# A change to a kernel

A Trainium2 kernel in Tile. Each change is traced through the code before it is run; then its result is given, and at the end why.

## The inputs

From the reference program:

~~~python
kernel_name = 'mk_xattn_ffn_d4_seqx_r4_9437e5'
~~~

The reference program's inputs, by name, type and shape:

~~~text
x: float32 [16, 256, 256]
ctx_1024: float32 [16, 256, 256]
mask_BxS2_ik0: int32 [16, 256]
L0_xattn_Wq: float32 [256, 256]
L0_xattn_Wk: float32 [256, 256]
L0_xattn_Wv: float32 [256, 256]
L0_ffn_Wg: float32 [8, 256]
L0_ffn_ln_scale: float32 [8, 256]
L0_ffn_ln_bias: float32 [8, 256]
L0_ffn_W1: float32 [8, 256, 64]
L0_ffn_b1: float32 [8, 64]
L0_ffn_W2: float32 [8, 64, 256]
L0_ffn_b2: float32 [8, 256]
L1_xattn_w_q: float32 [256, 256]
L1_xattn_w_kv: float32 [256, 512]
L1_xattn_w_proj: float32 [256, 256]
L1_xattn_b_proj: float32 [256]
L1_xattn_g_x: float32 [256]
L1_xattn_b_x: float32 [256]
L1_xattn_g_kv: float32 [256]
L1_xattn_b_kv: float32 [256]
L1_ffn_Wg: float32 [256, 16]
L1_ffn_W1: float32 [16, 256, 1024]
L1_ffn_A1: float32 [16, 256, 16]
L1_ffn_B1: float32 [16, 16, 1024]
L1_ffn_W2: float32 [16, 1024, 256]
L1_ffn_A2: float32 [16, 1024, 16]
L1_ffn_B2: float32 [16, 16, 256]
L2_xattn_Wq: float32 [256, 256]
L2_xattn_bq: float32 [256]
L2_xattn_Wk: float32 [256, 256]
L2_xattn_bk: float32 [256]
L2_xattn_Wv: float32 [256, 256]
L2_xattn_bv: float32 [256]
L2_xattn_Wo: float32 [256, 256]
L2_xattn_bo: float32 [256]
L2_ffn_ln1_w: float32 [256]
L2_ffn_c_attn_w: float32 [256, 768]
L2_ffn_c_proj_w: float32 [256, 256]
L2_ffn_ln2_w: float32 [256]
L2_ffn_router_w: float32 [256, 8]
L2_ffn_w1: float32 [256, 4096]
L2_ffn_w2: float32 [4096, 256]
L3_xattn_g1: float32 [256]
L3_xattn_b1: float32 [256]
L3_xattn_g2: float32 [256]
L3_xattn_b2: float32 [256]
L3_xattn_Wq: float32 [256, 512]
L3_xattn_Wkv: float32 [256, 1024]
L3_xattn_Wout: float32 [512, 256]
L3_xattn_bout: float32 [256]
L3_ffn_weight: float32 [256, 256]
L3_ffn_bias: float32 [256]
~~~

## The kernel

This version passes the check below. Parts that the changes do not touch are left out, as marked.

~~~python
from contextlib import ExitStack, contextmanager
import ml_dtypes
import numpy as np
import concourse.bass as bass
import concourse.tile as tile
from concourse import bass_isa, mybir
F32 = mybir.dt.float32
BF16 = mybir.dt.bfloat16
BF = ml_dtypes.bfloat16
I32 = mybir.dt.int32
U32 = mybir.dt.uint32
AF = mybir.ActivationFunctionType
# ... lines 13 to 16 left out
P = 128
B = 16
S = 256
D = 256
NI = S // P
NC = D // P
# ... lines 23 to 26 left out
CAUSAL_FILL = -1e30
FP8_MAX = 448.0
FAR = 2.0 ** 20
def bcast(ap, axis, n):
    ap = ap.unsqueeze(axis)
    shape = list(ap.shape)
    shape[axis] = n
    return ap.to_broadcast(shape)
FILL_ROW = 8
HN, HD = 8, 64
class Stack:
    def __init__(self, ctx, tc, aps):
        self.ctx, self.tc, self.nc, self.a = ctx, tc, tc.nc, aps
        pool = lambda name, bufs, **kw: ctx.enter_context(tc.tile_pool(name=name, bufs=bufs, **kw))
        self.keep = pool("keep", 1)
# ... lines 42 to 46 left out
        self.fetches, self.puts = [], []
    def name(self, what):
        self.uid += 1
        return f"{what}_{self.uid}"
    @contextmanager
    def psum(self, big, out, one):
        with ExitStack() as ctx:
            pool = lambda name, bufs: ctx.enter_context(
                self.tc.tile_pool(name=self.name(name), bufs=bufs, space=bass.MemoryType.PSUM)
            )
            self.ps_big, self.ps_o, self.ps_1 = pool("ps_big", big), pool("ps_o", out), pool("ps_1", one)
            yield
    def tile(self, pool, shape, tag, dtype=F32):
        return pool.tile(shape, dtype, tag=tag, name=self.name(tag))
    def constants(self):
        nc = self.nc
        self.ident = self.tile(self.keep, [P, P], "ident")
        nc.scalar.dma_start(self.ident, self.a["c_ident"])
        self.ones = self.tile(self.keep, [1, P], "ones")
        nc.vector.memset(self.ones, 1.0)
        self.mhalf = self.tile(self.keep, [P, NI], "mhalf")
        nc.gpsimd.memset(self.mhalf, -0.5)
        self.ident_b = self.loaded("c_ident_b", [P, P], BF16)
        self.sel = self.loaded("c_sel_max", [P, 2, P], BF16)
        self.causal = self.loaded("c_causal", [P, P], BF16)
        self.fill_ones = self.loaded("c_fill_ones", [P, P], BF16)
        self.odd = self.loaded("c_odd", [P, 1])
        self.fill_col = self.loaded("c_fill_col", [P, 1])
        self.sel_col = self.loaded("c_sel_col", [P, 2])
        self.vs = []
        for n in range(3):
            v = self.tile(self.keep, [P, NI, 16, 32], f"v{n}")
            nc.gpsimd.memset(v, 1.0)
            self.vs.append(v)
        self.negs = []
        for n in range(2):
            m = self.tile(self.keep, [P, NI, P], f"neg{n}", BF16)
            nc.vector.memset(m, 0.0)
            r = m.rearrange("p i (j r) -> p i j r", r=32)
            nc.vector.memset(r[:, :, :, FILL_ROW : FILL_ROW + 3], 1.0)
            self.negs.append(m)
        self.spot = self.tile(self.keep, [1, 1], "spot")
    def loaded(self, key, shape, dtype=F32):
        t = self.tile(self.keep, shape, key, dtype)
        self.nc.scalar.dma_start(t, self.a[key])
        return t
    def load_rows(self, first, behind):
        nc = self.nc
        for b in range(first, behind):
            t = self.tile(self.keep, [P, NI, D], f"x{b}")
            nc.sync.dma_start(t, self.a["x"][b].rearrange("(i p) d -> p i d", p=P))
            self.x.append(t)
    def context(self, pool, b):
        t = self.tile(pool, [P, NI, D], "ctx")
# ... lines 101 to 106 left out
    def row(self, pool, key, n=D):
# ... lines 108 to 110 left out
    def row_all(self, pool, key, n=D):
# ... lines 112 to 114 left out
    def matrix(self, pool, src, tag, n):
        t = self.tile(pool, [P, src.shape[0] // P, n], tag)
        self.nc.sync.dma_start(t, src.rearrange("(c p) n -> p c n", p=P))
        return t
    def mean_var(self, pool, src, tag):
        nc = self.nc
        st = self.tile(pool, [P, NI, nc.vector.BN_STATS_DIM], tag + "st")
        mv = self.tile(pool, [P, NI, nc.vector.BN_AGGR_DIM], tag + "mv")
        for i in range(NI):
            nc.vector.bn_stats(st[:, i, :], src[:, i, :])
            nc.vector.bn_aggr(mv[:, i, :], st[:, i, :])
        return mv
    def rstd(self, pool, mv, tag, twice=False):
# ... lines 128 to 130 left out
        if twice:
            nc.gpsimd.tensor_scalar(t, mv[:, :, 1], 1.0 + EPS, EPS * EPS, ALU.mult, ALU.add)
        else:
            nc.gpsimd.tensor_scalar(t, mv[:, :, 1], EPS, None, ALU.add)
        nc.gpsimd.tensor_tensor(r, t, self.mhalf, ALU.pow)
        return r
    def centred(self, pool, src, mv, r, tag):
        t = self.tile(pool, [P, NI, D], tag)
        for i in range(NI):
            self.nc.vector.tensor_scalar(
                t[:, i, :], src[:, i, :], mv[:, i, 0:1], r[:, i : i + 1], ALU.subtract, ALU.mult
            )
        return t
    def transposed(self, src, dst, scale=None, shift=None):
        nc = self.nc
        ps = self.tile(self.ps_1, [P, NC, S], "ps1")
        for c in range(NC):
            for i in range(NI):
                nc.tensor.transpose(
                    ps[:, c, i * P : (i + 1) * P], src[:, i, c * P : (c + 1) * P], self.ident
                )
        if scale is None:
            nc.scalar.copy(dst, ps)
            return
        for c in range(NC):
            nc.scalar.activation(
                dst[:, c, :], ps[:, c, :], AF.Identity,
                bias=0.0 if shift is None else shift[:, c : c + 1], scale=scale[:, c : c + 1],
            )
    def attention16(self, *, after=None, **how):
        nc, tc = self.nc, self.tc
        with ExitStack() as ctx:
            pool = lambda name, bufs: ctx.enter_context(
                tc.tile_pool(name=self.name(name), bufs=bufs, reuse_waits="tile")
            )
            self.att1, self.att, self.att3 = pool("a1", 1), pool("a2", 2), pool("a3", 3)
            self.pTs, self.att6 = pool("a4", 4), pool("a6", 6)
            ctx.enter_context(self.psum(2, 1, 3))
            own = how.get("own", False)
            with tc.manual_schedule(engines=ALL):
                work = [{"b": b} for b in range(B)]
                at = lambda b: work[b] if 0 <= b < B else None
                if not own:
                    for b in range(2):
                        work[b]["ctx"] = self.context(self.att, b)
                if self.ready:
                    self.ready.standing(self.att1)
                for it in range(-3, B + (2 if after else 1)):
                    if self.ready and 0 <= it + 4 < B:
                        self.fetches += self.ready.fetched(it + 4)
                    self.iteration(
                        at(it - 2), at(it - 1), at(it), at(it + 1), at(it + 2), at(it + 3), at(it + 4), after, how
                    )
                while self.puts:
                    self.puts.pop(0)()
        self.ready = None
    def iteration(self, wr, wo_, we, wm, wf, wn, wl, after, how):
        none = iter(())
        f = self.project(wf, **how) if wf else none
        n = self.norm(wn, **how) if wn else none
        r = wr["after"] if wr and after else none
        causal, masked = how.get("causal", False), how.get("masked", False)
        def step(*gs):
            for g in gs:
                next(g, None)
        for s in range(8):
            self.scores(we, wm, s, causal, masked, how["scale"])
# ... lines 198 to 249 stand in the diff
            if wm or wr:
                for jobs in [self.fetches or self.puts] + ([self.puts] if s in (1, 3) else []):
                    if jobs:
                        jobs.pop(0)()
        for go in self.fetches:
            go()
        self.fetches = []
    def norm(self, w, *, own=False, inner=False, q_twice=False, kv_norm=False, masked=False, o_add=None, **_):
        nc, two = self.nc, self.att
        b = w["b"]
        xs = self.x[b]
        if masked:
            w["raw"] = self.tile(self.att1, [P, S], "raw", I32)
            nc.sync.dma_start(w["raw"], self.a["mask_BxS2_ik0"][b].partition_broadcast(P))
        results = self.ready.combine(b) if self.ready else iter(())
        for _ in range(3):
            for _ in range(3):
                next(results, None)
            yield
        mv = self.mean_var(self.att6, xs, "x")
        r = self.rstd(two, mv, "x", q_twice)
        if inner:
            w["mv"], w["r"] = mv, self.rstd(self.att6, mv, "y")
        yield
        w["xn"] = self.centred(two, xs, mv, r, "xn")
        if o_add is not None:
            nc.gpsimd.tensor_tensor(xs, xs, bcast(o_add, 1, NI), ALU.add)
        cn = w.get("ctx")
        if kv_norm:
            cmv = self.mean_var(two, cn, "c")
            r = self.rstd(two, cmv, "c")
        yield
        if kv_norm:
            for i in range(NI):
                nc.vector.tensor_scalar(
                    cn[:, i, :], cn[:, i, :], cmv[:, i, 0:1], r[:, i : i + 1], ALU.subtract, ALU.mult
                )
        yield
    def project(self, w, *, wq, wk, wv, own=False, relu=False, q_scale=None, q_shift=None, kv_scale=None,
                kv_shift=None, q_add=None, k_add=None, v_add=None, masked=False, **_):
        nc, two, three = self.nc, self.att, self.att3
        b = w["b"]
        if masked:
# ... lines 293 to 298 stand in the diff
            self.transposed(w["ctx"], cT, kv_scale, kv_shift)
        yield
        q = self.tile(three, [P, 2, S], "q")
# ... lines 302 to 357 stand in the diff
        t, e, jj = s // 4, s // 2 % 2, s % 2
        rows = lambda j: slice(32 * j, 32 * j + (32 if e else 16))
        group = lambda j: slice(32 * j, 32 * j + 32)
        if we:
            pe = self.tile(self.ps_big, [P, 2, NI, S], "psb")
        if wm:
            pm = self.tile(self.ps_big, [P, 2, NI, S], "psb")
        for i in range(NI):
            at = slice(i * P, (i + 1) * P)
            for u in range(2):
                if we:
                    j = 2 * jj + u
                    q, k = we["q"][e], we["k"]
                    lo = i * P if causal else 0
                    nc.tensor.matmul(
                        pe[:, u, i, lo:S], k[rows(j), t, at], q[rows(j), t, lo:S], start=True, stop=False
                    )
                if wm:
                    j = 2 * (1 - jj) + u
                    q, k = wm["q"][e], wm["k"]
                    hi = (i + 1) * P if causal else S
                    nc.tensor.matmul(
                        pm[:, u, i, 0:hi], q[rows(j), t, at], k[rows(j), t, 0:hi], start=True,
                        stop=not (causal or masked),
                    )
                if we:
                    j = 2 * jj + u
                    sel = self.sel[:, e, :] if not masked else we["fill"][:, e, at]
                    nc.tensor.matmul(
                        pe[:, u, i, lo:S], sel[group(j)], we["negT"][t][group(j), lo:S], start=False, stop=True
                    )
                if wm and masked:
                    j = 2 * (1 - jj) + u
                    nc.tensor.matmul(
                        pm[:, u, i, :], self.fill_ones[group(j)], wm["fill"][group(j), 0, :],
# ... lines 393 to 400 stand in the diff
            if not causal:
                nc.scalar.activation(pT, pe, AF.Exp, scale=scale)
            else:
                for i in range(NI):
                    nc.scalar.activation(
                        pT[:, :, i, i * P : S], pe[:, :, i, i * P : S], AF.Exp, scale=scale
                    )
                    diag = pT[:, :, i, i * P : (i + 1) * P]
                    nc.gpsimd.affine_select(
                        out=diag, in_=diag, pattern=[[0, 2], [1, P]], base=0,
                        channel_multiplier=-1, compare_op=ALU.is_ge, fill=0.0,
                    )
        if wm:
            into = wm["max"][:, t, :, e, 2 * (1 - jj) : 2 * (1 - jj) + 2].rearrange("p i u -> p u i")
            if causal:
                for i in range(NI):
                    nc.vector.tensor_reduce(
                        into[:, :, i], pm[:, :, i, 0 : (i + 1) * P], AX.X, ALU.max, negate=True
                    )
            else:
                nc.vector.tensor_reduce(into, pm, AX.X, ALU.max, negate=True)
    def negated(self, w, t):
        nc = self.nc
        m = w["max"][:, t].rearrange("p i e j -> p i j e")
        rows = self.negs[t].rearrange("p i (j r) -> p i j r", r=32)
        left = m
        for n in range(3):
            into = rows[:, :, :, n : n + 6 : 3]
            nc.vector.tensor_copy(into, left)
            if n < 2:
                r = self.tile(self.att, [P, NI, 4, 2], "left")
                nc.vector.tensor_tensor(r, left, into, ALU.subtract)
                left = r
    def negated_turned(self, w, t):
        nc = self.nc
        ps = self.tile(self.ps_1, [P, S], "ps1", BF16)
        for i in range(NI):
            nc.tensor.transpose(ps[:, i * P : (i + 1) * P], self.negs[t][:, i, :], self.ident_b)
        negT = self.tile(self.att3, [P, S], f"negT{t}", BF16)
        nc.scalar.copy(negT, ps)
        w.setdefault("negT", {})[t] = negT
    def times_v(self, w, g, causal):
# ... lines 443 to 447 left out
        for i in range(NI):
            lo = i * P if causal else 0
# ... lines 450 to 455 left out
        if e == 1:
            uT = self.tile(self.att1, [P, 2, S], "uT")
            nc.scalar.copy(uT, po)
            w["uT", t] = uT
    def quotients(self, w, t):
        nc = self.nc
        if t == 0:
            w["o"] = self.tile(self.att1, [P, NI, D], "o")
        ps = self.tile(self.ps_1, [P, NI, 2, P], "ps1")
        for i in range(NI):
            for e in range(2):
                nc.tensor.transpose(ps[:, i, e, :], w["uT", t][:, e, i * P : (i + 1) * P], self.ident)
        ps = ps.rearrange("p i e (j r) -> p i (e j) r", r=32)
        inv = self.tile(self.small, [P, NI, 8], "inv")
        nc.vector.reciprocal(inv, ps[:, :, :, 16])
        o = w["o"].rearrange("p i (h d) -> p i h d", d=16)
        nc.vector.tensor_tensor(o[:, :, 8 * t : 8 * t + 8, :], ps[:, :, :, 0:16], bcast(inv, 3, 16), ALU.mult)
    def turned(self, w, *, wo=None, **_):
        if wo is None:
            self.nc.vector.tensor_tensor(self.x[w["b"]], self.x[w["b"]], w["o"], ALU.add)
            return
# ... lines 477 to 497 stand in the diff
        nc.gpsimd.tensor_copy(keep, raw)
        nc.gpsimd.tensor_scalar(keep, keep, 0.0, None, ALU.is_equal)
        fill = self.tile(self.att3, [P, 2, S], "fill", BF16)
        for e in range(2):
            nc.gpsimd.tensor_scalar(
                fill[:, e, :], keep, self.fill_col, self.sel_col[:, e : e + 1], ALU.mult, ALU.add
            )
        nc.gpsimd.tensor_scalar(keep, keep, -1.0, 1.0, ALU.mult, ALU.add)
        return keep, fill
    def weights16(self, name, out=True):
        keys = ("wq", "wk", "wv") + (("wo",) if out else ())
        return {k: self.matrix(self.aw, self.a[name + k], k, D) for k in keys}
    def attention64(self, *, after, **how):
        nc, tc = self.nc, self.tc
        with ExitStack() as ctx:
            pool = lambda name, bufs, **kw: ctx.enter_context(
                tc.tile_pool(name=self.name(name), bufs=bufs, reuse_waits="tile", **kw)
            )
            space = dict(space=bass.MemoryType.PSUM)
            self.att1, self.att, self.pTs = pool("a1", 1), pool("a2", 2), pool("a4", 4)
            self.ps_m, self.ps_t, self.ps_1 = pool("ps_m", 2, **space), pool("ps_t", 1, **space), pool("ps_1", 3, **space)
            self.left = iter(())
            with tc.manual_schedule(engines=ALL):
                work = [{"b": b, "P": {}, "PT": {}, "oT": None} for b in range(B)]
                at = lambda b: work[b] if 0 <= b < B else None
                for b in range(2):
                    work[b]["ctx"] = self.context(self.att, b)
                self.ready.standing(self.att1)
                for it in range(-2, B + 2):
                    if 0 <= it + 3 < B:
                        self.fetches += self.ready.fetched(it + 3)
                    self.turn64(at(it - 1), at(it), at(it + 1), at(it + 2), at(it + 3), after, how)
        self.ready = None
    def turn64(self, wo_, we, wf, wn, wl, after, how):
        none = iter(())
        f = self.project64(wf, **how) if wf else none
        n = self.norm64(wn, **how) if wn else none
        def step(*gs):
            for g in gs:
                next(g, None)
        for s in range(8):
            w, t = (wo_, s // 2 + 2) if s < 4 else (we, s // 2 - 2)
            if s % 2 == 0:
                if w:
# ... lines 542 to 555 stand in the diff
                    self.times_v64(w, t)
                if we:
                    self.exponentials64(we, 0)
                step(n)
                if wl and wl["b"] > 1:
                    wl["ctx"] = self.context(self.att, wl["b"])
            elif s == 2:
                step(f)
            elif s == 3:
                if we:
                    self.quotients64(we, 0)
                step(f)
                if w:
                    self.times_v64(w, t)
# ... lines 570 to 578 stand in the diff
                    self.times_v64(w, t)
                if wo_:
                    self.projected64(wo_, 0, **how)
                step(n)
            elif s == 6:
# ... lines 584 to 591 stand in the diff
                    self.times_v64(w, t)
                step(n, self.left)
                if we:
# ... lines 595 to 601 stand in the diff
        self.fetches = []
    def norm64(self, w, *, o_add, **_):
        nc, two = self.nc, self.att
        b = w["b"]
        xs, cn = self.x[b], w["ctx"]
        results = self.ready.combine(b)
        for _ in range(2):
            for _ in range(2):
                next(results, None)
            yield
        mv = self.mean_var(two, xs, "x")
        r = self.rstd(two, mv, "x", True)
        yield
        w["xn"] = self.centred(two, xs, mv, r, "xn")
        nc.gpsimd.tensor_tensor(xs, xs, bcast(o_add, 1, NI), ALU.add)
        cmv = self.mean_var(two, cn, "c")
        r = self.rstd(two, cmv, "c")
        yield
        for i in range(NI):
            nc.vector.tensor_scalar(
                cn[:, i, :], cn[:, i, :], cmv[:, i, 0:1], r[:, i : i + 1], ALU.subtract, ALU.mult
            )
        yield
    def project64(self, w, *, wq, wk, wv, scale, q_scale, q_shift, kv_scale, kv_shift, **_):
# ... lines 626 to 631 stand in the diff
            into = w[key] = self.tile(two, [P, 4, S], key)
            for t in range(0, 4, 2):
                ps = self.tile(self.ps_1, [P, 2, S], "ps1")
                for u in range(2):
                    for c in range(NC):
                        nc.tensor.matmul(
                            ps[:, u, :], m[:, c, (t + u) * P : (t + u + 1) * P], src[:, c, :],
                            start=c == 0, stop=c == NC - 1,
                        )
                if key == "q":
                    nc.scalar.mul(into[:, t : t + 2, :], ps, scale)
                else:
                    nc.scalar.copy(into[:, t : t + 2, :], ps)
                yield
        v = w["v"] = self.tile(two, [P, NI, HN * HD], "v")
        for i in range(NI):
            ps = self.tile(self.ps_1, [P, HN * HD], "ps1")
            for c in range(NC):
                nc.tensor.matmul(ps, cT[:, c, i * P : (i + 1) * P], wv[:, c, :], start=c == 0, stop=c == NC - 1)
            nc.scalar.copy(v[:, i, :], ps)
        w["sum"], w["neg"] = self.tile(two, [P, 4, 2, NI], "sum"), self.tile(two, [P, 4, 2, NI], "neg")
        yield
    def scores64(self, w, t):
        q, k = w["q"], w["k"]
        pm = w["pm"] = self.tile(self.ps_m, [P, 2, NI, S], "psm")
        for i in range(NI):
            for u in range(2):
                rows = slice(HD * u, HD * u + HD)
                self.nc.tensor.matmul(
                    pm[:, u, i, :], q[rows, t, i * P : (i + 1) * P], k[rows, t, :], start=True, stop=True
                )
    def largest64(self, w, t):
        self.nc.vector.tensor_reduce(w["neg"][:, t], w["pm"], AX.X, ALU.max, negate=True)
        w["pm", t] = w["pm"]
    def exponentials64(self, w, t):
        p, pm = self.tile(self.pTs, [P, 2, NI, S], "P"), w.pop(("pm", t))
        w["P"][t] = p
        for u in range(2):
            for i in range(NI):
                self.nc.scalar.activation(
                    p[:, u, i, :], pm[:, u, i, :], AF.Exp, bias=w["neg"][:, t, u, i : i + 1],
                    accum_out=w["sum"][:, t, u, i : i + 1],
                )
    def quotients64(self, w, t):
        nc = self.nc
        inv = self.tile(self.small, [P, 2, NI], "inv")
        nc.vector.reciprocal(inv, w["sum"][:, t])
        p = w["P"][t]
        nc.gpsimd.tensor_tensor(p, p, bcast(inv, 3, S), ALU.mult)
    def turned64(self, w, t, u):
        nc, p = self.nc, w["P"][t]
        if u == 0:
            w["PT"][t] = self.tile(self.att, [P, 2, NI, S], "PT")
        ps = self.tile(self.ps_t, [P, NI, S], "pst")
        for kt in range(NI):
            for i in range(NI):
                nc.tensor.transpose(ps[:, kt, i * P : (i + 1) * P], p[:, u, i, kt * P : (kt + 1) * P], self.ident)
        nc.vector.tensor_copy(w["PT"][t][:, u], ps)
    def times_v64(self, w, t):
        nc = self.nc
        pT = w["PT"].pop(t)
        if t == 0:
            w["oT"] = self.tile(self.att, [P, 4, S], "oT")
        po = self.tile(self.ps_1, [P, S], "ps1")
# ... lines 696 to 701 left out
        nc.scalar.copy(w["oT"][:, t, :], po)
    def projected64(self, w, i, *, wo, **_):
        nc, xs = self.nc, self.x[w["b"]][:, i, :]
        ps = self.tile(self.ps_1, [P, D], "ps1")
        for c in range(4):
            nc.tensor.matmul(ps, w["oT"][:, c, i * P : (i + 1) * P], wo[:, c, :], start=c == 0, stop=c == 3)
        nc.vector.tensor_tensor(xs, ps, xs, ALU.add)
    def weights64(self, pool):
        return {k: self.tile(pool, [P, 4 if k == "wo" else NC, D if k == "wo" else HN * HD], k) for k in ("wq", "wk", "wv", "wo")}
# ... lines 711 to 714 left out
    def layer0(self):
        nc, tc, a = self.nc, self.tc, self.a
        with ExitStack() as ctx:
            own = ctx.enter_context(tc.tile_pool(name="l0", bufs=1))
# ... lines 719 to 734 left out
                ps = self.tile(self.ps_1, [1, 512], "ps1")
# ... lines 736 to 742 left out
            def after(b, rows):
                mv = self.mean_var(self.att, rows, "i")
                rs = self.rstd(self.att, mv, "i", True)
                yield
                xn = self.centred(self.att, rows, mv, rs, "rn")
                yield
                yield from r.route(self.att, b, xn)
            with tc.tile_pool(name="l0w", bufs=1) as one:
# ... lines 751 to 756 left out
    def layer1(self):
        nc, tc, a = self.nc, self.tc, self.a
        with ExitStack() as ctx:
            own = ctx.enter_context(tc.tile_pool(name="l1", bufs=1))
# ... lines 761 to 769 left out
            def low_rank(e, half):
                at = slice(half * 512, half * 512 + 512)
                def first():
# ... lines 773 to 775 left out
                    for c in range(NC):
                        ps = self.tile(self.ps_1, [P, 512], "ps1")
                        nc.tensor.matmul(ps, a1[:, c * P : (c + 1) * P], b1, start=True, stop=True)
                        into = r.w1[:, e, c, at]
                        nc.vector.tensor_tensor(into, ps, into, ALU.add)
                def second():
# ... lines 782 to 784 left out
                    for f in range(0, 4, 2):
                        ps = self.tile(self.ps_1, [P, 2, D], "ps1")
                        for u in range(2):
                            nc.tensor.matmul(ps[:, u, :], a2[:, (f + u) * P : (f + u + 1) * P], b2, start=True, stop=True)
                        into = r.w2[:, e, 4 * half + f : 4 * half + f + 2, :]
                        nc.vector.tensor_tensor(into, ps, into, ALU.add)
                return first, second
            def after(b, rows):
                mv = self.mean_var(self.att, rows, "i")
                rs = self.rstd(self.att, mv, "i")
                yield
                xn = self.centred(self.att, rows, mv, rs, "rn")
                yield
                yield from r.route(self.att, b, xn)
            self.chores += [r.constants, *(load(e) for e in range(4))]
            self.chores += [go for e in range(4) for half in range(2) for go in low_rank(e, half)]
            self.attention16(
                scale=0.25, q_twice=True, q_scale=col("L1_gx"), q_shift=col("L1_bx"), kv_norm=True,
# ... lines 803 to 807 left out
    def layer2_attention(self):
        w = self.next_weights
        with self.tc.tile_pool(name="l2a", bufs=1) as own:
            self.attention16(
                scale=0.25, q_add=self.column(own, "L2_bq", 2), k_add=self.column(own, "L2_bk", 2),
                v_add=self.row_all(own, "L2_bv"), o_add=self.row_all(own, "L2_bo"), **w,
            )
    def layer2_ffn(self, loads):
        nc, tc, a = self.nc, self.tc, self.a
        with ExitStack() as ctx:
            own = ctx.enter_context(tc.tile_pool(name="l2", bufs=1))
# ... lines 819 to 823 left out
            def load(e):
                def go():
                    at = slice(e * 512, e * 512 + 512)
# ... lines 827 to 830 left out
            def after(b, rows):
                mv = self.mean_var(self.att, rows, "i")
                rs = self.rstd(self.att, mv, "i")
                yield
                xn = self.centred(self.att, rows, mv, rs, "rn")
                nc.gpsimd.tensor_tensor(self.x[b], self.x[b], rows, ALU.add)
                yield
                yield from r.route(self.att, b, xn)
# ... lines 839 to 842 left out
    def layer3_attention(self, w):
        nc, a = self.nc, self.a
        with self.tc.tile_pool(name="l3", bufs=1) as own:
            col = lambda key: self.column(own, key, 2)
            def after(b, rows):
                mv = self.mean_var(self.att, rows, "i")
                rs = self.rstd(self.att, mv, "i")
                yield
                xn = self.centred(self.att, rows, mv, rs, "rn")
                yield
                xnT = self.xnT[:, b]
                self.transposed(xn, xnT)
                yield
                nc.vector.tensor_reduce(
                    self.x_maxes[:, b : b + 1], xnT, AX.XY, ALU.max, apply_absolute_value=True
                )
                yield
            self.attention64(
                after=after, scale=0.125, q_scale=col("L3_g1"), q_shift=col("L3_b1"), kv_scale=col("L3_g2"),
# ... lines 862 to 885 left out
    def layer3(self, out, w):
        nc, tc = self.nc, self.tc
        with ExitStack() as ctx:
# ... lines 889 to 891 left out
            wt, bias = self.tile(one, [P, NC, D], "w"), self.tile(one, [P, D], "L3_bias")
            wq = self.tile(one, [P, NC, D], "wq8", BF16)
# ... lines 894 to 904 left out
            two = pool("q2", 2)
            ps_1 = ctx.enter_context(tc.tile_pool(name="psq", bufs=4, space=bass.MemoryType.PSUM))
# ... lines 907 to 926 left out
    def run(self, out):
# ... lines 928 to 934 left out
        with self.tc.tile_pool(name="l3w", bufs=1) as pool:
# ... lines 936 to 938 left out
class Routed:
    rows = B * S
    region = rows + P
    most = 132
    def __init__(self, stack, pool, *, e, k, run, hidden, gate, tag, scale=None):
        self.s, self.nc = stack, stack.nc
        self.e, self.k, self.run, self.hidden, self.scale = e, k, run, hidden, scale
# ... lines 946 to 948 left out
        self.tiles = self.rows * k * run // e // P + (run - 1 if self.by_choice else 0)
        self.all_tiles = self.tiles if self.by_choice else self.rows * min(k, run) // P + run - 1
        tile = lambda shape, name, dtype=F32: s.tile(pool, shape, name, dtype)
        keep = lambda shape, name, dtype=F32: s.tile(s.keep, shape, name + tag, dtype)
# ... lines 953 to 961 left out
        def load(key, shape, dtype=F32, part=None):
            t = self.c[key] = tile(shape, key, dtype)
            src = s.a[f"{key}_{tag}"] if f"{key}_{tag}" in s.a else s.a[key]
# ... lines 965 to 972 left out
        self.next = tile([P, run], "next")
# ... lines 974 to 980 left out
        self.group, self.scatters = "scatters" + tag, []
        self.bound = run * self.region - 1
    def constants(self):
        for t, src in self.todo:
            self.nc.sync.dma_start(t, src)
        self.nc.vector.tensor_copy(self.next, self.c["c_base"])
    def clear(self, pool):
        z = self.s.tile(pool, [P, 4, D], "zeros")
        into = self.s.results.rearrange("(p r) d -> p r d", p=P)
# ... lines 990 to 996 left out
    def route(self, pool, b, xn):
# ... lines 998 to 1000 left out
        xT = s.tile(s.att1, [P, NC, S], "rT")
        s.transposed(xn, xT, self.scale)
        yield
        lg = s.tile(s.ps_1, [P, NI, e], "ps1")
# ... lines 1005 to 1035 left out
        ps = s.tile(s.ps_1, [P, 3, run], "ps1")
# ... lines 1037 to 1086 left out
    def ends(self, pool):
# ... lines 1088 to 1090 left out
        rows, whole = tile([P, run], "rows"), tile([P, run], "whole", I32)
# ... lines 1092 to 1096 left out
        sums, end = tile([P, run, run], "sums"), tile([P, run], "end")
# ... lines 1098 to 1101 left out
        step = tile([P, run], "step")
# ... lines 1103 to 1109 left out
        expert, before, most = tile("expert"), tile("before"), tile("most")
# ... lines 1111 to 1125 left out
    def indices(self, pool, rows, n, end):
# ... lines 1127 to 1129 left out
        shift, edge, more = tile([P, run], "shift"), tile([P, run], "edge"), tile([P, run], "more")
# ... lines 1131 to 1153 left out
        at = tile(list(pos.shape), "at")
# ... lines 1155 to 1159 left out
    def experts(self, func):
# ... lines 1161 to 1169 left out
        with ExitStack() as ctx:
            pool = lambda name, bufs, **kw: ctx.enter_context(tc.tile_pool(name=s.name(name), bufs=bufs, **kw))
            one, two, four, eight = pool("r1", 1), pool("r2", 2), pool("r4", 4), pool("r8", 8)
            ps = pool("rps", 2, space=bass.MemoryType.PSUM)
            rows, n, end, last, step = self.ends(one)
# ... lines 1175 to 1177 left out
            both = s.tile(one, [P, 2], "both")
# ... lines 1179 to 1197 left out
            def registers(t):
                if t % 8 == 0:
                    at = slice(t, min(t + 8, P))
                    _, r = nc.values_load_multi_w_load_instructions(
# ... lines 1202 to 1204 left out
                    _, p = nc.values_load_multi_w_load_instructions(
# ... lines 1206 to 1216 left out
            def turned(x):
                pt = s.tile(ps, [P, NC, P], "psx")
                for c in range(NC):
                    nc.tensor.transpose(pt[:, c, :], x[:, c * P : (c + 1) * P], s.ident)
                xT = s.tile(four, [P, NC, P], "exT")
                if self.scale is None:
                    nc.vector.tensor_copy(xT, pt)
                else:
                    nc.vector.tensor_tensor(xT, pt, bcast(self.scale, 2, P), ALU.mult)
                return xT
# ... lines 1227 to 1260 left out
            def result(into, place, hT):
# ... lines 1262 to 1271 left out
                nc.scalar.dma_start(self.results[into, :], y)
            with tc.manual_schedule(engines={eng.PE}):
                ahead, many = 6, self.tiles
                x, xT, h = {}, {}, {}
# ... lines 1276 to 1278 left out
                for t in range(2):
                    xT[t] = turned(x.pop(t))
                h[0] = hiddens(places[0], xT.pop(0))
                for t in range(many):
# ... lines 1283 to 1286 left out
                    if t + 1 < many:
                        h[t + 1] = hiddens(places[t + 1], xT.pop(t + 1))
                    if t + 2 < many:
                        xT[t + 2] = turned(x.pop(t + 2))
# ... lines 1291 to 1295 left out
            with tc.If(more > many):
                left = self.all_tiles - many
                no = s.tile(one, [1, left], "no")
                nc.sync.dma_start(no, a["c_tile_no"][:, many : many + left])
                done = s.tile(one, [1, left, run], "rdone")
                nc.vector.tensor_tensor(done, bcast(no, 2, run), bcast(end[0:1], 1, left), ALU.is_ge)
                first, expert = self.table(one, "r", done, [1, left], no, n, last, step)
                late = s.tile(one, [1, 2, left], "late", I32)
                nc.vector.tensor_copy(late[:, 0, :], first)
                nc.vector.tensor_scalar(late[:, 1, :], expert, float(unit), None, ALU.mult)
                with tc.For_i(0, left, 1) as t:
                    start = nc.values_load(late[:, 0, bass.ds(t, 1)], engines=[eng.SP], max_val=far, **limits)
                    place = nc.values_load(late[:, 1, bass.ds(t, 1)], engines=[eng.PE], max_val=most, **limits)
                    hT = hiddens_turned(0, hiddens(place, turned(load(start))))
                    result(bass.ds((t + many) * P, P), place, hT)
            s.ready = self
    def standing(self, pool):
        self.turns = []
        for u in range(2):
            y = self.s.tile(pool, [P, NI, self.slots, D], f"fetched{u}")
# ... lines 1316 to 1328 left out
    def combine(self, b):
        nc, y, xs = self.nc, self.turns[b % 2], self.s.x[b]
        if self.k == 1:
            yield nc.vector.tensor_tensor(xs, y[:, :, 0, :], xs, ALU.add)
            return
        for i in range(NI):
            for j in range(self.slots):
                yield nc.vector.scalar_tensor_tensor(
                    xs[:, i, :], y[:, i, j, :], self.gates[:, NI * b + i, j : j + 1], xs[:, i, :],
                    ALU.mult, ALU.add,
                )
def split(w):
    w = w.reshape(*w.shape[:-1], 2, 2, 4, 16)
    return np.swapaxes(w, -3, -2).reshape(*w.shape[:-4], 256)
def columns(v):
    return np.ascontiguousarray(v.reshape(-1, P).T)
def laid_out(i):
    i = {k: np.asarray(v) for k, v in i.items()}
    a = {k: i[k] for k in ("x", "ctx_1024", "mask_BxS2_ik0")}
    place = np.arange(P) % 32
    a["c_ident"] = np.eye(P, dtype=np.float32)
    a["c_ident_b"] = a["c_ident"].astype(BF)
    a["c_odd"] = (place >= 16).astype(np.float32)[:, None]
    a["c_sel_col"] = np.stack([(place // 3 == e).astype(np.float32) for e in range(2)], 1)
    a["c_sel_max"] = np.repeat(a["c_sel_col"][:, :, None], P, 2).astype(BF)
    is_fill = (place >= FILL_ROW) & (place < FILL_ROW + 3)
    a["c_fill_ones"] = np.repeat(is_fill[:, None], P, 1).astype(BF)
    fill, col = 4.0 * MASK_FILL, np.zeros(P, np.float32)
    for n in range(3):
        part = float(np.float32(fill).astype(BF))
        col[place == FILL_ROW + n] = part
        fill -= part
    a["c_fill_col"] = col[:, None]
    above = np.arange(P)[None, :] > np.arange(P)[:, None]
    a["c_causal"] = np.where(above, CAUSAL_FILL, 0.0).astype(BF)
    every = lambda x: np.broadcast_to(np.asarray(x, np.float32), (P, *np.shape(x)))
    for tag, (e, k, run) in {"L0": (8, 1, 8), "L1": (16, 4, 4), "L2": (8, 2, 8)}.items():
        a[f"c_below_{tag}"] = every(np.tril(np.ones((run, e)), -1))
        a[f"c_upto_{tag}"] = every(np.tril(np.ones((run, run))))
    a["c_before"] = np.triu(np.ones((P, P)), 1).astype(BF)
    a["c_ones_b"] = np.ones((P, P), BF)
    a["c_jk"] = every(np.arange(2))
    a["c_base"] = every(np.arange(8) * Routed.region)
    a["c_p"] = np.arange(P, dtype=np.float32)[:, None]
    a["c_tile_no"] = np.arange(Routed.most, dtype=np.float32)[None]
    a["L0_wq"], a["L0_wk"] = split(i["L0_xattn_Wq"].T), split(i["L0_xattn_Wk"].T)
    a["L0_wv"] = i["L0_xattn_Wv"].T
    a["L0_wg"], a["L0_ls"], a["L0_lb"] = i["L0_ffn_Wg"].T, i["L0_ffn_ln_scale"].T, i["L0_ffn_ln_bias"].T
    a["L0_w1"], a["L0_b1"] = i["L0_ffn_W1"], i["L0_ffn_b1"].reshape(1, 512)
    a["L0_w2"], a["L0_b2"] = i["L0_ffn_W2"], i["L0_ffn_b2"][None]
    a["L1_wq"], a["L1_wk"] = split(i["L1_xattn_w_q"]), split(i["L1_xattn_w_kv"][:, :D])
    a["L1_wv"], a["L1_wo"] = i["L1_xattn_w_kv"][:, D:], i["L1_xattn_w_proj"]
    a["L1_bo"] = i["L1_xattn_b_proj"]
    for k in ("g_x", "b_x", "g_kv", "b_kv"):
        a["L1_" + k.replace("_", "")] = columns(i["L1_xattn_" + k])
# ... lines 1384 to 1391 left out
    a["L2f_wq"], a["L2f_wk"], a["L2f_wv"] = split(qkv[:, :D]), split(qkv[:, D : 2 * D]), qkv[:, 2 * D :]
# ... lines 1393 to 1401 left out
    return {k: np.ascontiguousarray(v) for k, v in a.items()}
def kernel(**inputs):
# ... lines 1404 to 1411 left out
    out = nc.dram_tensor("out", (B, S, D), F32, kind="ExternalOutput").ap()
# ... lines 1413 to 1416 left out
~~~

## The check

Each version is built for the chip and then run in the instruction-level simulator with its race detector on. The run must end, and the outputs must be finite and agree with the reference within bounds. A version can fail by a data race, a semaphore race, a deadlock, NaN or inf, wrong values, a read of memory that it has not written, or a refusal by the build. The simulator fills memory that was never written with NaN and refuses most reads of bytes that still belong to an earlier tile. Tile gives a tile its slot at its first write; tiles of one tag take their slots in the order in which the code first writes them, while other ready work may be reordered; a deadlock over slots is found when the kernel is built.

## Change 1, to the kernel above

~~~diff
--- before.py
+++ after.py
@@ -198,52 +198,54 @@
             if s == 0:
                 if wo_:
                     self.times_v(wo_, 3, causal)
-                step(f)
-                step(r)
+                step(f, r, n)
+            elif s == 1:
+                step(f, r)
                 if we:
                     self.negated(we, 1)
-                step(n)
                 if wl and not how.get("own") and wl["b"] > 1:
                     wl["ctx"] = self.context(self.att, wl["b"])
-            elif s == 1:
-                if we:
-                    self.negated_turned(we, 1)
-                step(f)
-                step(r)
+                step(n)
             elif s == 2:
                 if we:
                     self.times_v(we, 0, causal)
                 if wo_:
                     self.quotients(wo_, 1)
-                step(r)
-                step(n)
+                step(f)
             elif s == 3:
-                step(f)
-                step(n)
+                if we:
+                    self.negated_turned(we, 1)
+                step(f, f, r, n)
             elif s == 4:
                 if we:
                     self.times_v(we, 1, causal)
-                if wo_:
-                    self.turned(wo_, **how)
-                step(r)
+                step(f)
                 if wm:
                     self.negated(wm, 0)
                 step(n)
             elif s == 5:
-                if wm:
-                    self.negated_turned(wm, 0)
-                step(f)
-                step(r)
+                if wo_:
+                    self.turned(wo_, **how)
+                step(f, r)
             elif s == 6:
                 if we:
                     self.times_v(we, 2, causal)
+                if wm:
+                    self.negated_turned(wm, 0)
+                if we:
                     self.quotients(we, 0)
-                if wo_ and how.get("inner"):
-                    wo_["inner"] = self.centred(self.att, self.x[wo_["b"]], wo_["mv"], wo_["r"], "inner")
-                step(n)
+                if wo_:
+                    if how.get("inner"):
+                        wo_["inner"] = self.centred(self.att, self.x[wo_["b"]], wo_["mv"], wo_["r"], "inner")
+                    self.projected(wo_, 0, **how)
+                step(r, n)
             else:
+                step(f)
                 if wo_:
-                    self.projected(wo_, after, **how)
+                    self.projected(wo_, 1, **how)
+                    if after is not None:
+                        wo_["after"] = after(wo_["b"], wo_.get("inner", self.x[wo_["b"]]))
+                        next(wo_["after"])
                 step(n)
                 for _ in range(min(3, len(self.chores))):
                     self.chores.pop(0)()
@@ -293,6 +295,7 @@
             keep, w["fill"] = self.key_mask(w["raw"])
         xT = self.tile(self.att1, [P, NC, S], "xT")
         self.transposed(w["xn"], xT, q_scale, q_shift)
+        yield
         cT = xT
         if not own:
             cT = self.tile(self.att1, [P, NC, S], "cT")
@@ -302,56 +305,51 @@
         qo = self.tile(three, [P, 2, S], "qo")
         k = self.tile(three, [P, 2, S], "k")
         w["q"], w["k"] = (q, qo), k
-        ps = self.channels(wq, xT)
-        if q_add is not None:
-            nc.vector.tensor_tensor(q, ps, bcast(q_add, 2, S), ALU.add)
-            nc.vector.tensor_scalar(qo, q, self.odd, None, ALU.mult)
-        elif relu:
-            nc.vector.tensor_scalar(q, ps, 0.0, None, ALU.max)
-            nc.vector.tensor_scalar(qo, ps, 0.0, self.odd, ALU.max, ALU.mult)
-        else:
-            nc.vector.tensor_copy(q, ps)
-            nc.scalar.activation(qo, ps, AF.Copy, scale=self.odd)
-        yield
-        ps = self.channels(wk, cT)
-        if masked:
-            nc.vector.tensor_tensor(k, ps, bcast(keep, 1, 2), ALU.mult)
-        elif relu:
-            nc.scalar.activation(k, ps, AF.Relu)
-        elif k_add is not None:
-            for t in range(2):
-                nc.scalar.activation(k[:, t, :], ps[:, t, :], AF.Identity, bias=k_add[:, t : t + 1])
-        else:
-            nc.scalar.copy(k, ps)
-        yield
-        ps = self.tile(self.ps_1, [P, NI, D], "ps1")
+        for t in range(2):
+            ps, into, odd = self.channels(wq, xT, t), q[:, t, :], qo[:, t, :]
+            if q_add is not None:
+                nc.vector.tensor_scalar(into, ps, q_add[:, t : t + 1], None, ALU.add)
+                nc.scalar.activation(odd, into, AF.Copy, scale=self.odd)
+            elif relu:
+                nc.vector.tensor_scalar(into, ps, 0.0, None, ALU.max)
+                nc.vector.tensor_scalar(odd, ps, 0.0, self.odd, ALU.max, ALU.mult)
+            else:
+                nc.vector.tensor_copy(into, ps)
+                nc.scalar.activation(odd, ps, AF.Copy, scale=self.odd)
+            yield
+        for t in range(2):
+            ps, into = self.channels(wk, cT, t), k[:, t, :]
+            if masked:
+                nc.vector.tensor_tensor(into, ps, keep, ALU.mult)
+            elif relu:
+                nc.scalar.activation(into, ps, AF.Relu)
+            elif k_add is not None:
+                nc.scalar.activation(into, ps, AF.Identity, bias=k_add[:, t : t + 1])
+            else:
+                nc.scalar.copy(into, ps)
+            yield
+        v = w["v"] = self.vs[b % 3]
+        w["max"] = self.tile(two, [P, 2, NI, 2, 4], "max")
         for i in range(NI):
+            ps = self.tile(self.ps_1, [P, D], "ps1")
             for c in range(NC):
                 nc.tensor.matmul(
-                    ps[:, i, :], cT[:, c, i * P : (i + 1) * P], wv[:, c, :], start=c == 0, stop=c == NC - 1
+                    ps, cT[:, c, i * P : (i + 1) * P], wv[:, c, :], start=c == 0, stop=c == NC - 1
                 )
-        v = self.vs[b % 3]
-        into = v[:, :, :, 0:16]
-        part = ps.rearrange("p i (h d) -> p i h d", h=16)
-        if relu:
-            nc.scalar.activation(into, part, AF.Relu)
-        elif v_add is not None:
-            for i in range(NI):
-                nc.vector.tensor_tensor(
-                    into[:, i], part[:, i], v_add.rearrange("p (h d) -> p h d", h=16), ALU.add
-                )
-        else:
-            nc.scalar.copy(into, part)
-        w["v"] = v
-        w["max"] = self.tile(two, [P, 2, NI, 2, 4], "max")
-        yield
-    def channels(self, w, src):
-        ps = self.tile(self.ps_1, [P, 2, S], "ps1")
-        for t in range(2):
-            for c in range(NC):
-                self.nc.tensor.matmul(
-                    ps[:, t, :], w[:, c, t * P : (t + 1) * P], src[:, c, :], start=c == 0, stop=c == NC - 1
-                )
+            into, part = v[:, i, :, 0:16], ps.rearrange("p (h d) -> p h d", h=16)
+            if relu:
+                nc.scalar.activation(into, part, AF.Relu)
+            elif v_add is not None:
+                nc.vector.tensor_tensor(into, part, v_add.rearrange("p (h d) -> p h d", h=16), ALU.add)
+            else:
+                nc.scalar.copy(into, part)
+            yield
+    def channels(self, w, src, t):
+        ps = self.tile(self.ps_1, [P, S], "ps1")
+        for c in range(NC):
+            self.nc.tensor.matmul(
+                ps, w[:, c, t * P : (t + 1) * P], src[:, c, :], start=c == 0, stop=c == NC - 1
+            )
         return ps
     def scores(self, we, wm, s, causal, masked, scale):
         nc = self.nc
@@ -393,8 +391,11 @@
                         start=False, stop=True,
                     )
             if wm and causal:
-                for u in range(2):
-                    nc.tensor.matmul(pm[:, u, i, at], self.ident_b, self.causal, start=False, stop=True)
+                for g in range(4):
+                    for u in range(2):
+                        nc.tensor.matmul(
+                            pm[:, u, i, at], self.ident_b[group(g)], self.causal[group(g)], start=False, stop=g == 3
+                        )
         if we:
             pT = self.tile(self.pTs, [P, 2, NI, S], "pT")
             we["pT", s] = pT
@@ -477,21 +478,16 @@
         oT = self.tile(self.att1, [P, NC, S], "oT")
         self.transposed(w["o"], oT)
         w["oT"] = oT
-    def projected(self, w, after, *, wo=None, **_):
-        nc = self.nc
-        rows = w.get("inner", self.x[w["b"]])
-        if wo is not None:
-            ps = self.tile(self.ps_1, [P, NI, D], "ps1")
-            for i in range(NI):
-                for c in range(NC):
-                    nc.tensor.matmul(
-                        ps[:, i, :], w["oT"][:, c, i * P : (i + 1) * P], wo[:, c, :],
-                        start=c == 0, stop=c == NC - 1,
-                    )
-            nc.vector.tensor_tensor(rows, ps, rows, ALU.add)
-        if after is not None:
-            w["after"] = after(w["b"], rows)
-            next(w["after"])
+    def projected(self, w, i, *, wo=None, **_):
+        if wo is None:
+            return
+        rows = w.get("inner", self.x[w["b"]])[:, i, :]
+        ps = self.tile(self.ps_1, [P, D], "ps1")
+        for c in range(NC):
+            self.nc.tensor.matmul(
+                ps, w["oT"][:, c, i * P : (i + 1) * P], wo[:, c, :], start=c == 0, stop=c == NC - 1
+            )
+        self.nc.vector.tensor_tensor(rows, ps, rows, ALU.add)
     def key_mask(self, raw):
         nc = self.nc
         keep = self.tile(self.att1, [P, S], "keep")
@@ -542,14 +538,10 @@
                     self.turned64(w, t, 0)
                 if we:
                     self.scores64(we, s // 2)
-                if w:
-                    self.turned64(w, t, 1)
-                if we:
-                    self.largest64(we, s // 2)
             elif we and s > 1:
                 self.exponentials64(we, s // 2)
             if s == 0:
-                step(n, self.left)
+                step(f)
             elif s == 1:
                 step(f)
                 if w:
@@ -570,9 +562,6 @@
                 step(self.left, n)
             elif s == 4:
                 step(f)
-                if we:
-                    self.quotients64(we, 1)
-                step(self.left)
             elif s == 5:
                 step(f)
                 if w:
@@ -584,8 +573,6 @@
                 if wo_:
                     self.projected64(wo_, 1, **how)
                     self.left = after(wo_["b"], self.x[wo_["b"]])
-                if we:
-                    self.quotients64(we, 2)
             else:
                 step(f)
                 if w:
@@ -595,7 +582,20 @@
                     self.quotients64(we, 3)
                 for _ in range(min(3, len(self.chores))):
                     self.chores.pop(0)()
-            if we and self.fetches and s % 2:
+            if s % 2 == 0:
+                if w:
+                    self.turned64(w, t, 1)
+                if we:
+                    self.largest64(we, s // 2)
+                if s == 0:
+                    step(n, self.left)
+                elif s == 4:
+                    if we:
+                        self.quotients64(we, 1)
+                    step(self.left)
+                elif s == 6 and we:
+                    self.quotients64(we, 2)
+            elif we and self.fetches:
                 self.fetches.pop(0)()
         for go in self.fetches:
             go()
@@ -626,6 +626,7 @@
         nc, two = self.nc, self.att
         xT, cT = self.tile(self.att1, [P, NC, S], "xT"), self.tile(self.att1, [P, NC, S], "cT")
         self.transposed(w["xn"], xT, q_scale, q_shift)
+        yield
         self.transposed(w["ctx"], cT, kv_scale, kv_shift)
         yield
         for key, m, src in (("q", wq, xT), ("k", wk, cT)):
~~~

### Trace

1. The hunks in diff order.
- `iteration`: moves the steps of `f`, `n`, `r` and moves `negated`, `negated_turned`, `turned`, `projected` (tags `ps1`, `negT*`, `oT`, `ctx`).
- `project`: splits the work into eight segments, with `ps1` now `[P, S]` or `[P, D]`.
- `scores`: the causal addition becomes four matmuls of 32 rows for each `u` instead of one of 128 rows, into `pm` (tag `psb`).
- `projected`: one row block per call.
- `turn64`: moves `turned64(...,1)`, `largest64`, `quotients64` and some steps to the end of even `s`.
- `project64`: one more yield.

2. Does each generator still finish? `project` yields after xT, cT, q0, q1, k0, k1, v0 and v1, which is 8. The steps of `f` are 1,1,1,2,1,1,0,1 for s=0..7, also 8. `norm` has 3+1+1+1 = 6 segments, and its steps come at s=0,1,3,4,6,7, also 6. `r` had five steps at 0,1,2,4,5 and now has five at 0,1,3,5,6. All counts are kept.

3. Is `ctx` overwritten early? Pool `a2` has two slots, so batch it+4 takes the slot of it+2 (`wf`). `self.transposed(w["ctx"], cT, ...)` is now segment 2, at s=1. `wl["ctx"] = self.context(...)` follows `step(f, r)` in that same branch, so the reader precedes it in code order.

4. Do `xT`, `cT`, `raw` and `keep` hold, with one slot each? xT is written at s=0 and last read by q1 at s=3, or by v1 at s=7 when `own`. cT is written at s=1 and last read at s=7. The next xT comes at s=0 of the next trip. `raw` is read by `key_mask` in f's first segment, and `step(f, r, n)` runs `f` before `n` writes the new one. `keep` is last read by k1 at s=4.

5. Maxima. `negated(we, 1)` at s=1 reads max[:,1], completed at s=7 of the previous trip. `negated_turned(we, 1)` at s=3 makes negT[1], first needed at s=4, where `t = s // 4` becomes 1. For `wm`, `negated(wm, 0)` at s=4 follows the scores of s=0..3. negT[0] is made at s=6 and read at s=0 of the next trip. `negs[0]` and `negs[1]` are each read before their next write.

6. Output path. uT,0 is written at s=4 and read at s=6. uT,1 is written at s=0 and read at s=2. `o` has one slot: `turned(wo_)` reads it at s=5, and `quotients(we, 0)` starts the new one at s=6. oT is written at s=5 and read by `projected(...,0)` at s=6 and `projected(...,1)` at s=7. `inner` is built just before `projected(wo_, 0)`, and `after` starts once both halves are added. v of `wf` goes to slot (it+2)%3, that of `wo_`, whose last reader `times_v(wo_, 3)` is at s=0 while the write is at s=5.

7. Operands. `q_add[:, t : t + 1]` is `[P, 1]` from a two-column tile, a legal pointer scalar. `activation(odd, into, AF.Copy, scale=self.odd)` reads SBUF that VectorE wrote, and Tile orders the two. `keep` `[P, S]` matches ps `[P, S]`. Each new ps1 is at most 1 KiB, inside one bank. PSUM stays at 4+1+3 = 8 banks.

8. Could ps1's three slots deadlock? The printed ps1 tiles are consumed in the call that fills them. `route`'s lg and its 3-wide ps have hidden readers (lines 1005 to 1086), and whether they span a yield cannot be seen.

9. `turn64`. `project64` has xT, cT, 2, 2, 1 = 7 segments, and steps at 0,1,2,3,4,5,7 make 7. `scores64` at even s and `largest64` later in the same s both precede `exponentials64` at the next odd s, which pops `("pm", t)`. `quotients64(we, 1)` ends s=4, and turned64 of t=1 is at s=6. `quotients64(we, 2)` ends s=6, and its turn is at s=0. PT's u=1 half is written before `times_v64` at odd s. The wf ctx is read at s=1, before the wl load.

10. Causal matmuls, by value. The sum over g of ident_b[32g:32g+32].T @ causal[same] is the full causal block. Only g=3 has stop, and start belongs to the earlier `pm` matmul. The sum is exact.

11. Causal matmuls, by bank. `pm` is `[P, 2, NI, S]` fp32, 2048 B per u, so u picks the bank. The row tile comes from the operands' start partition: 32*g here. The score matmul `q[rows(j), t, at]` with j = 2*(1-jj)+u uses row tile j. Before the change each bank was written by row tile j only (`fill_ones[group(j)]` keeps to it too) or by a matmul over all 128 rows. Now bank u receives row tiles 0, 1, 2, 3 and the score's j. The Trainium skill's PSUM page says different row tiles may not access one bank at the same time, that software must synchronize them, and that measured overlaps raise error 1004 or give wrong sums.

12. Does anything order them? Take jj=0, i=1. The order is pe(u=1) on row tile 1 with 128 fp32 columns, pm(u=1) on row tile 3 with 256 fp32 columns into bank 1, the sel matmul on row tile 1, then (g0,u0) on row tile 0 into bank 0 and (g0,u1) on row tile 0 into bank 1. No full-height matmul stands between them. pm(u=1) has twice the columns of pe(u=1), and the sel matmul waits only behind row tile 1. So (g0,u1) can write bank 1 while row tile 3 still streams into it. All are TensorE instructions, so Tile adds no semaphore.

13. Does the g-outer, u-inner nesting close it? Between (g0,u0) and (g1,u0) stands (g0,u1) on row tile 0, which delays g1 by about one matmul, so those neighbours barely miss each other. That spacing is timing, not a wait, and it does not cover the score matmul of step 12. Matmuls starting and ending in program order does not prevent overlap in time.

14. Weighing. Generator counts, slots and moved reads all close on printed lines. The open fault is `pm[:, u, i, at], self.ident_b[group(g)]`: several row tiles accumulating into one PSUM bank with no ordering, in every causal layer. If the check follows bank access per row tile, a PSUM conflict is the first failure. If it treats TensorE as strictly serial, the values are right and the version would pass. The forecast is a data race on the `pm` banks.

Verdict before the run: it fails with a data race (chance of passing: 36 in 100).

### Result

The version failed with a data race.

~~~text
PsumBankConflict: PSUM bank conflict (core 0): PE WRITE(psb_4748_21144) and the earlier PE WRITE(psb_4748_21144) both use PSUM bank 0, partitions 0-31, and nothing orders them: the earlier instruction is PE instruction #12326 and engine PE is only synchronized with PE instructions through #12319. PSUM collision: two Tensor Engine matmuls from different row tiles (stationary operands at SBUF partitions 64 and 0, tiling mode 32x128) write the same PSUM bank quadrant (partitions 0-127 and 0-127) without ordering. The PE array runs different row tiles of one tiling mode concurrently; on trn2 this is NRT error 1004 (PSUM_COLLISION) at 4 or more fp32 columns per matmul and silently wrong sums at 1-2 columns.
Prior Instruction I-21145 :  PE Matmult out=[dt.float32@psb_4748_21144_set:[[1024, 128], [1, 128]]] in=[dt.float32@k_4733_21093_set+32768:[[512, 16], [1, 128]], dt.float32@q_4731_21091_set+32768:[[512, 16], [1, 128]]] start_tensor_calc=True stop_tensor_calc=False tile_size=(32, 128) tile_position=(64, 0) 
Current Instruction I-21147 :  PE Matmult out=[dt.float32@psb_4748_21144_set:[[1024, 128], [1, 128]]] in=[dt.bfloat16@c_causal_7_78_set:[[128, 32], [1, 128]], dt.bfloat16@c_ident_b_5_74_set:[[128, 32], [1, 128]]] start_tensor_calc=False stop_tensor_calc=False tile_size=(32, 128) tile_position=(0, 0) ldweights=False 
~~~

## Trying a fix

Step 11 found this row-tile clash. Its instance here is I-21145, the score matmul of `pm` with j=2, u=0, at partition 64, against I-21147, causal block g=0 at partition 0, both in bank 0 of `psb_4748`.

~~~diff
--- before.py
+++ after.py
@@ -392,9 +392,6 @@
                     )
             if wm and causal:
-                for g in range(4):
-                    for u in range(2):
-                        nc.tensor.matmul(
-                            pm[:, u, i, at], self.ident_b[group(g)], self.causal[group(g)], start=False, stop=g == 3
-                        )
+                for u in range(2):
+                    nc.tensor.matmul(pm[:, u, i, at], self.ident_b, self.causal, start=False, stop=True)
         if we:
             pT = self.tile(self.pTs, [P, 2, NI, S], "pT")
~~~

The causal addition again spans all 128 rows, the form that passed before the change, so banks 0 and 1 of `pm` receive only one 32-row tile each plus full-height matmuls. The sum is unchanged and no slot or yield moves. The remaining risk is a second fault hidden behind the early stop; the printed lifetimes all close, so a pass is likely. Chance of passing: 85 in 100.

The patched version passed the check.

The run confirms that the row split of the causal addition was the fault and that the rest of the change passes with it; it was not run on a chip. The patch cures the fault, since full-height matmuls no longer put a second 32-row tile into a `pm` bank. It gives up that one hunk, the four 32-row pieces, and keeps the rest. No other printed place needs the same repair.

## Why change 1 failed

The rule comes from the message and the skill's PSUM page: two TensorE matmuls from different row tiles of one tiling mode may not write the same PSUM bank and quadrant unordered. Before the change the causal addition used all 128 rows of `self.ident_b`, so it was not a second row tile of one tiling mode. A chip is harmed: both sources give error 1004 at four or more columns.

The trace in hindsight. The forecast was right, and for the right cause. Steps 11 and 12 decided it, and both hold. Step 12 worked the u=1, i=1 case (row tiles 3 and 0); the message names an earlier instance of the same hazard, with u=0 and i=0. The segment counts of `project`, `norm` and `project64` (8, 6 and 7) and the five steps of `r` recount correctly; the segments of `route` are on left-out lines. Step 13's "barely miss each other" was a timing guess, which the results leave open. Step 8 rested on left-out lines; the patched version leaves those lines alone and passes, so the `ps1` doubt closes. Step 14's alternative, a check that treats TensorE as strictly serial, is refuted by the message.

To carry over. When a full-height matmul that accumulates into PSUM is split into 32-row pieces, list the SBUF start partition and the row count of the stationary operand of every matmul that writes each bank and quadrant. Those of one tiling mode must share one row tile, unless something orders them; a full-height matmul beside them is not a second row tile of that mode.
